# A change to a kernel

A Trainium2 kernel in Tile. Each change is traced through the code before it is run; then its result is given, and at the end why.

## The inputs

The reference program's inputs, by name, type and shape:

~~~text
L0_attn_hidden_states: float32 [16, 256, 128]
L0_attn_Wq: float32 [128, 128]
L0_attn_Wk: float32 [128, 128]
L0_attn_Wv: float32 [128, 128]
L0_attn_conv_q: float32 [128, 4]
L0_attn_conv_k: float32 [128, 4]
L0_attn_conv_v: float32 [128, 4]
L0_attn_Wb: float32 [4, 128]
L0_attn_Wmix: float32 [4, 128]
L0_attn_norm_w: float32 [32]
L0_attn_Wo: float32 [128, 128]
L0_ffn_Wq: float32 [128, 128]
L0_ffn_bq: float32 [128]
L0_ffn_Wk: float32 [128, 128]
L0_ffn_bk: float32 [128]
L0_ffn_Wv: float32 [128, 128]
L0_ffn_bv: float32 [128]
L0_ffn_Wo: float32 [128, 128]
L0_ffn_bo: float32 [128]
L0_ffn_gW: float32 [128, 8]
L0_ffn_gb: float32 [8]
L0_ffn_W1: float32 [8, 128, 256]
L0_ffn_b1: float32 [8, 256]
L0_ffn_W2: float32 [8, 256, 128]
L0_ffn_b2: float32 [8, 128]
L0_ffn_ln1_g: float32 [128]
L0_ffn_ln1_b: float32 [128]
L0_ffn_ln2_g: float32 [128]
L0_ffn_ln2_b: float32 [128]
L1_attn_w_in: float32 [128, 512]
L1_attn_conv_w: float32 [256, 1, 4]
L1_attn_conv_b: float32 [256]
L1_attn_w_B: float32 [256, 16]
L1_attn_w_C: float32 [16, 256]
L1_attn_w_out: float32 [256, 128]
L1_ffn_Wg: float32 [8, 128]
L1_ffn_W1: float32 [8, 256, 128]
L1_ffn_W2: float32 [8, 128, 256]
L1_ffn_W3: float32 [8, 256, 128]
L2_attn_w1: float32 [128, 128]
L2_attn_w2: float32 [128, 128]
L2_attn_v: float32 [128, 1]
L2_ffn_centroids: float32 [8, 128]
L2_ffn_ln_g: float32 [128]
L2_ffn_ln_b: float32 [128]
L2_ffn_w1: float32 [8, 128, 512]
L2_ffn_b1: float32 [8, 512]
L2_ffn_w2: float32 [8, 512, 128]
L2_ffn_b2: float32 [8, 128]
L3_attn_pos_embed: float32 [4, 256, 128]
L3_attn_W_Q: float32 [16, 128, 64]
L3_attn_b_Q: float32 [16, 64]
L3_attn_W_K: float32 [16, 128, 64]
L3_attn_b_K: float32 [16, 64]
L3_attn_W_V: float32 [16, 128, 64]
L3_attn_b_V: float32 [16, 64]
L3_attn_W_O: float32 [16, 64, 128]
L3_attn_b_O: float32 [128]
L3_ffn_gate_w: float32 [6, 128]
L3_ffn_gate_b: float32 [6]
L3_ffn_ew1: float32 [6, 128, 128]
L3_ffn_ew2: float32 [6, 128, 128]
L3_ffn_ew3: float32 [6, 128, 128]
L3_ffn_fc1: float32 [128, 128]
L3_ffn_fc2: float32 [128, 128]
L3_ffn_fc3: float32 [128, 128]
~~~

## The kernel

This version passes the check below. Parts that the changes do not touch are left out, as marked.

~~~python
from contextlib import ExitStack, contextmanager
import numpy as np
import concourse.bass as bass
import concourse.tile as tile
from concourse import mybir
from concourse.ap import dram_disjoint_views
FP = mybir.dt.float32
FR = mybir.dt.float32r
HP = mybir.dt.float16
I32 = mybir.dt.int32
AF = mybir.ActivationFunctionType
ALU = mybir.AluOpType
# ... lines 13 to 17 left out
NTL = NT // P
# ... lines 19 to 22 left out
def _consts():
# ... lines 24 to 34 left out
    c["utri"] = np.triu(np.ones((P, P), np.float32), 1)
# ... lines 36 to 122 left out
class Ctx:
    pass
def rsqrt(K, pool, x, n, eps, scale=1.0, tag="rs"):
# ... lines 126 to 138 left out
def load(K, pool, name, shape=None, eng=None, tag=None):
# ... lines 140 to 147 left out
def load_split(K, pool, name, scale=WS, cols=None):
# ... lines 149 to 159 left out
def split(K, pool, t, name, scale=WS, out=None):
# ... lines 161 to 167 left out
def mm3(K, out, l, r, start=True, stop=True, place=False):
# ... lines 169 to 176 left out
def bank(K, lane=None):
    K.turn += 1
    if lane is None:
        lane = K.lane[K.turn % len(K.lane)]
    return K.ps.tile([P, 512], FP, name=f"ps{lane}", bufs=K.banks[lane])
@contextmanager
def lane(K, *lanes):
    old, K.lane = K.lane, lanes
    yield
    K.lane = old
def lanes(K, es, *n):
    K.ps = es.enter_context(K.tc.tile_pool(name=f"psum{K.turn}", bufs=1, space=PSUM))
    K.banks, K.lane = n, (0, 1)
# ... lines 190 to 212 left out
def x_normal(K, out, x, ln, blk, eng=0):
# ... lines 214 to 220 left out
def ln_rows(K, wk, x, g, b, tag, eng=None):
# ... lines 222 to 227 left out
def transposed_parts(K, pool, x, tag, bufs=None, place=False):
    nc = K.nc
    n = x.shape[1]
    ps = bank(K)[:, : 128 * n]
# ... lines 232 to 248 left out
class Dispatch:
    def __init__(self, K, es, E, name):
        nc = K.nc
        self.K, self.E = K, E
# ... lines 253 to 258 left out
        self.run = p.tile([P, E], FP, name=name + "_run")
        nc.gpsimd.memset(self.run, 0.0)
        self.pos = p.tile([P, NTL, 2], I32, name=name + "_pos")
        self.w = p.tile([P, NTL, 2], FP, name=name + "_w")
        self.ex = p.tile([P, 2, NTL], FP, name=name + "_e")
# ... lines 264 to 268 left out
    def scatter(self, rows, idx):
        self.K.nc.gpsimd.indirect_dma_start(
            out=self.views[self.nv], out_offset=bass.IndirectOffsetOnAxis(ap=idx, axis=0), in_=rows, in_offset=None
# ... lines 272 to 274 left out
        K, wk = self.K, self.wk
# ... lines 276 to 290 left out
    def place(self, blk, sel, rows):
        K, wk, E = self.K, self.wk, self.E
# ... lines 293 to 295 left out
        ps = bank(K)
        n = 4 * E
        bf = both.rearrange("p j e -> p (j e)")
        nc.tensor.matmul(ps[:, 0:n], K.utri, bf, start=True, stop=True)
# ... lines 300 to 303 left out
        nc.vector.tensor_tensor(base[:, 0], self.run, self.ecap, ALU.add)
        for j in range(4):
            nc.vector.tensor_tensor(base[:, j + 1], base[:, j], tot[:, j], ALU.add)
        nc.vector.tensor_tensor(self.run, base[:, 4], self.ecap, ALU.subtract)
# ... lines 308 to 313 left out
        nc.vector.tensor_reduce(self.ex[:, :, js], pf, AX.X, ALU.add)
# ... lines 315 to 321 left out
    def table(self, wk):
        K, E = self.K, self.E
        nc = K.nc
        tf = wk.tile([P, E, 2], FP, name="tailf")
        nc.vector.tensor_tensor(
            tf, self.etail.rearrange("p (e h) -> p e h", h=2), self.run.unsqueeze(2).to_broadcast([P, E, 2]), ALU.add
# ... lines 328 to 336 left out
        nc.vector.tensor_scalar(ni, self.run, 255.0, None, ALU.add)
# ... lines 338 to 366 left out
        exf = self.ex.rearrange("p s j -> p (s j)").unsqueeze(2).to_broadcast([P, n, E])
# ... lines 368 to 385 left out
        K = self.K
# ... lines 387 to 401 left out
class Delta:
# ... lines 403 to 405 left out
        self.K = K
# ... lines 407 to 439 left out
    def prepare(self, half, xn, G):
        K, wk = self.K, self.wk
# ... lines 442 to 448 left out
        for i in range(3):
# ... lines 450 to 460 left out
            yield
        kT, vT = acts[1:]
        ps = bank(K)
        mm3(K, ps, self.bm, parts(xn))
        th = wk.tile([P, 512], FP, name="thb")
        nc.scalar.activation(th, ps, AF.Tanh, scale=0.5 / WS)
# ... lines 467 to 470 left out
        yield
# ... lines 472 to 481 left out
        yield
# ... lines 483 to 486 left out
        yield
        for b in range(2):
# ... lines 489 to 499 left out
            yield
# ... lines 501 to 506 left out
            yield
# ... lines 508 to 512 left out
            yield
    def solve(self, G):
        K, wk = self.K, self.wk
# ... lines 516 to 518 left out
        for j in range(1, 31):
# ... lines 520 to 525 left out
            if j % 2 == 0:
                yield
        nc.vector.transpose(G.AT, A)
    def product(self, blocks, eng, rhs):
        K = self.K
        d = self.bd()
        bd_expand(K, eng, d, blocks)
        ps = bank(K).rearrange("p (n c) -> p n c", c=64)
# ... lines 534 to 536 left out
    def finish1(self, G, F):
        K, wk = self.K, self.wk
# ... lines 539 to 545 left out
        ps = self.product(G.AT[:, :, cs].rearrange("p i n -> p n i"), nc.scalar, vk)
        F.uw = wk.tile([P, 8, 2, 32], FP, name="uw", bufs=2)
        nc.scalar.activation(F.uw.rearrange("p n a i -> p (n a i)"), ps.rearrange("p n c -> p (n c)"), AF.Copy)
        yield
    def finish2(self, G, F):
        K, wk = self.K, self.wk
        nc = K.nc
        ps = self.product(F.kH, nc.vector, F.uw)
# ... lines 554 to 561 left out
        yield
    def finish3(self, G, F):
        K, wk = self.K, self.wk
        nc = K.nc
        ps = self.product(F.QK, nc.scalar, F.uw)
# ... lines 567 to 574 left out
        yield
# ... lines 576 to 578 left out
        for n in range(1, 7):
# ... lines 580 to 582 left out
            yield
        ps = bank(K, 5)[:, :224].rearrange("p (n v) -> p n v", n=7)
# ... lines 585 to 587 left out
        yield
    def finish5(self, G, F):
        K, wk = self.K, self.wk
# ... lines 591 to 596 left out
        yield
# ... lines 598 to 605 left out
        yield
    def finish6(self, G, F):
        K, wk = self.K, self.wk
        nc = K.nc
        oT = F.oT
        ps = bank(K, 5)
# ... lines 612 to 616 left out
        yield
    def begin(self, G, XNT):
        K, wk = self.K, self.wk
# ... lines 620 to 622 left out
        for half in range(2):
# ... lines 624 to 627 left out
            yield from self.prepare(half, xn, G)
        yield from self.solve(G)
    def finish(self, G):
        F = [Ctx() for _ in range(4)]
# ... lines 632 to 634 left out
        for t in range(4 + len(stages) - 1):
            for i in reversed(range(len(stages))):
                if 0 <= t - i < 4:
                    yield from stages[i](G, F[t - i])
    def run(self, XNT):
        G = [Ctx() for _ in range(4)]
        for g in range(4):
            G[g].g = g
            yield from self.begin(G[g], XNT)
            if g:
                yield from self.finish(G[g - 1])
        yield from self.finish(G[3])
def in_place(K, i):
    if K.mark:
        K.tc.add_manual_dep(i.ins, K.mark, K.after, reason="keeps its place beside other work")
class Beside:
    def __init__(self, K, pieces, lane):
        self.K, self.pieces, self.lane, self.n, self.done = K, pieces, lane, 0, False
    def until(self, n):
        while self.n < n and not self.done:
            with lane(self.K, self.lane):
                self.done = next(self.pieces, self) is self
            self.n += 1
class Attn0:
    def __init__(self, K, es, vec):
        nc = K.nc
        self.K = K
# ... lines 662 to 700 left out
    def project(self, C, blk, side):
        K, wk = self.K, self.wk
        nc = K.nc
        ps = bank(K)
        mm3(K, ps, (self.q, self.k)[side], parts(C.xn))
# ... lines 706 to 713 left out
    def queries(self, C, blk):
        K = self.K
        C.q = self.wk.tile([P, 4, 512], HP, name="stk")
        for r in range(4):
            K.nc.sync.dma_start(C.q[32 * r : 32 * r + 32], self.stacks(blk, 0)[:, :, r, :])
    def values(self, b, xn):
        K = self.K
# ... lines 721 to 733 left out
    def step(self, n, ev, at, Q, z):
        K, wk = self.K, self.wk
        nc = K.nc
        b, half = n // 2 % 2, n % 2
        S = Ctx()
# ... lines 739 to 762 left out
        def exps(g, r):
# ... lines 764 to 769 left out
            K.mark = nc.scalar.activation(pt, ps, AF.Exp, scale=1.0 / (WS * WS)).ins.name
# ... lines 771 to 807 left out
        K, wk = self.K, self.wk
# ... lines 809 to 816 left out
    def run(self, enter, first, done, beside):
        K, wk = self.K, self.wk
        plan = []
        def ev(t, f, on=1):
            plan.append((t, len(plan), f, on))
        for blk in range(NB):
            C = Ctx()
            C.z = {}
            def start(C=C, blk=blk):
                C.xn, C.xr = first(blk)
            t0 = 32 * blk
            ev(12 * blk - 25, lambda blk=blk: enter(blk))
            ev(t0 - 22, start)
            for side in (1, 0):
                ev(t0 - 20 - side, lambda C=C, blk=blk, side=side: self.project(C, blk, side))
            ev(t0 - 14, lambda C=C, blk=blk: self.queries(C, blk))
            for b in range(2):
                def vals(C=C, b=b):
                    self.values(b, C.xn)
                    C.z[b] = wk.tile([P, 2, P], FP, name="z")
                ev(t0 + 16 * b + 4.2, vals)
                for half in range(2):
                    self.step(4 * blk + 2 * b + half, ev, t0 + 16 * b + 8 * half, lambda C=C: C.q, lambda C=C, b=b: C.z[b])
                ev(t0 + 16 * b + 22, lambda C=C, b=b: self.out(b, C.z[b], C.xr))
            ev(t0 + 40, lambda C=C, blk=blk: done(blk, C.xr), 4)
        for t, _, f, on in sorted(plan, key=lambda e: e[:2]):
            beside(t)
            with lane(K, on):
                f()
    def gates(self, blk, dsp, x1, keep):
        K, wk = self.K, self.wk
# ... lines 848 to 885 left out
def l0_experts(K, es, dsp, dr):
# ... lines 887 to 893 left out
    T = [Ctx() for _ in range(MT)]
    n = dr.n
    def enter(t):
        dr.until(n + 4 * t)
        T[t].xt = transposed_parts(K, wk, dsp.tile(wk, t), "ext")
    def hidden(t):
# ... lines 900 to 907 left out
        for f in range(2):
            K.mark = nc.scalar.activation(
                hT[:, f, :], hp[:, 256 * f : 256 * f + 256], AF.Relu, bias=b1[:, bass.ds(ea + f, 1)], scale=1.0 / WS
            ).ins.name
# ... lines 912 to 926 left out
def layer0(K, stages):
    nc, tc = K.nc, K.tc
    xd = K.ap["x"]
    XNT = K.nc.dram_tensor("xnt0_d", [NB, P, 1024], HP, kind="Internal").ap()
# ... lines 931 to 933 left out
    with ExitStack() as es:
# ... lines 935 to 943 left out
        with lane(K, 0):
            with ExitStack() as ea:
# ... lines 946 to 964 left out
                dr = Beside(K, dl.run(XNT), 3)
                if "nodelta" in stages:
                    dr.done = True
                at.run(enter, first, done, lambda t: dr.until((t - 10) * 0.9))
            with ExitStack() as ee, lane(K, 0, 1):
# ... lines 970 to 972 left out
        with lane(K, 0):
            for blk in range(NB):
                rows = K.X[:, 4 * blk : 4 * blk + 4, :]
                nc.sync.dma_start(rows, blk_rows(KD, blk))
                dr.until(dr.n + 12)
# ... lines 978 to 980 left out
        dr.until(10000)
# ... lines 982 to 1003 left out
def onehot_slots(K, wk, lo, hi, name="oh"):
# ... lines 1005 to 1011 left out
def l1_route(K, st, wk, XNT, mx):
# ... lines 1013 to 1015 left out
    ps = bank(K)
# ... lines 1017 to 1022 left out
    ps = bank(K)
# ... lines 1024 to 1044 left out
    def search(v, first, rounds, tag):
        base = st.tile([P, 1], FP, name=tag)
        nc.vector.memset(base, first)
        for r in reversed(range(rounds)):
# ... lines 1049 to 1062 left out
            K.mark = nc.tensor.matmul(ps[:, 0:4], same, cv, start=True, stop=True).ins.name
            mx.until(mx.n + 1)
# ... lines 1065 to 1084 left out
    ps = bank(K)
# ... lines 1086 to 1091 left out
    ps = bank(K)
# ... lines 1093 to 1096 left out
    M = st.tile([P, E], FP, name="maxp")
# ... lines 1098 to 1103 left out
    C, _, _ = prefix(K, st, wk, eq, E, "pe")
    nc.vector.tensor_tensor(C, C, bc(R[:, 1]), ALU.is_le)
    nc.vector.tensor_tensor(C, C, eq, ALU.mult)
    nc.vector.tensor_tensor(sel, sel, C, ALU.add)
    C, lo, hi = prefix(K, st, wk, sel, E, "ps")
    idx = st.tile([P, E, 4], I32, name="idx1")
    slots(K, st, wk, C, lo, hi, E, idx, "s1")
    return idx, M
def prefix(K, st, wk, x, E, tag):
    nc = K.nc
    C = st.tile([P, E, 32], FP, name=tag + "C")
    nc.vector.tensor_tensor_scan(
        C.rearrange("p e w -> p (e w)"), K.carry[:, 0 : 32 * E], x.rearrange("p e w -> p (e w)"), 0.0, ALU.mult, ALU.add
    )
    t16 = wk.tile([P, E], HP, name=tag + "t")
    nc.vector.tensor_copy(t16, C[:, :, 31])
    ps = bank(K)
    nc.tensor.matmul(ps[:, 0:E], K.utri, t16, start=True, stop=True)
    lo = st.tile([P, E], FP, name=tag + "lo")
    nc.vector.tensor_copy(lo, ps[:, 0:E])
    nc.vector.tensor_tensor(C, C, lo.unsqueeze(2).to_broadcast([P, E, 32]), ALU.add)
    hi = st.tile([P, E], FP, name=tag + "hi")
    nc.vector.tensor_copy(hi, C[:, :, 31])
    return C, lo, hi
def slots(K, st, wk, C, lo, hi, E, idx, tag):
    nc = K.nc
    R = st.tile([P, E, 33], HP, name=tag + "R")
    nc.vector.tensor_copy(R[:, :, 0:32], C)
    nc.vector.tensor_copy(R[:, :, 32:33], K.pix.unsqueeze(1).to_broadcast([P, E, 1]))
    for e0 in range(0, E, 2):
        ps = bank(K)
# ... lines 1135 to 1146 left out
        nc.vector.scalar_tensor_tensor(idx[:, es], cw[:, :, :, 32], 32.0, n, ALU.mult, ALU.add)
def l1_mixer(K, wp, wk, XNT, S):
# ... lines 1149 to 1176 left out
    yield
    H = []
    for half in range(2):
        xcs = []
        for c in range(4):
            blk = 2 * c + half
            xc = wk.tile([P, 2, 512], FP, name="xc", bufs=4)
            for ch in range(2):
# ... lines 1185 to 1193 left out
                yield
# ... lines 1195 to 1205 left out
    for blk in range(NB):
        c, half = blk // 2, blk % 2
        yz = wk.tile([P, 2, 512], FP, name="yz")
        for ch in range(2):
# ... lines 1210 to 1214 left out
            yield
# ... lines 1216 to 1225 left out
    yield
def l1_experts(K, wp, wk, idx, M, XND, YD, mx):
# ... lines 1228 to 1234 left out
    for e in range(8):
        G = wk.tile([P, 4, D], FP, name="G", bufs=3)
        for t in range(4):
            nc.gpsimd.indirect_dma_start(out=G[:, t, :], out_offset=None, in_=XND, in_offset=bass.IndirectOffsetOnAxis(ap=idx[:, e, t : t + 1], axis=0))
# ... lines 1239 to 1242 left out
        ex = wk.tile([P, 4], FP, name="ex")
        zs = wk.tile([P, 1], FP, name="zs")
        nc.scalar.activation(ex, sp[:, 0:32].rearrange("p (t e) -> p t e", e=8)[:, :, e], AF.Exp, bias=nM[:, e : e + 1], scale=1.0 / WS, accum_out=zs)
# ... lines 1246 to 1249 left out
        nc.vector.tensor_scalar(ex, ex, rz, None, ALU.mult)
        hT = wk.tile([P, 2, 512], FP, name="hT1")
        for f in range(2):
# ... lines 1253 to 1257 left out
            K.mark = nc.scalar.activation(th, h1, AF.Tanh, scale=0.5 / WS).ins.name
            nc.vector.scalar_tensor_tensor(th, th, 1.0, h1, ALU.add, ALU.mult)
            nc.vector.tensor_tensor(hT[:, f], th, h3, ALU.mult)
            mx.until(mx.n + 1)
# ... lines 1262 to 1264 left out
        for t in range(4):
# ... lines 1266 to 1268 left out
            nc.vector.tensor_scalar(y[:, t], yp[:, s], ex[:, t : t + 1], None, ALU.mult)
            i = nc.gpsimd.indirect_dma_start(
                out=YD[t], out_offset=bass.IndirectOffsetOnAxis(ap=idx[:, e, t : t + 1], axis=0), in_=y[:, t, :], in_offset=None, compute_op=ALU.add
            )
            for o in last:
                K.tc.add_manual_dep(i.ins, o, K.after, reason="adds to the same rows in turn")
            new.append(i.ins.name)
        last = new
def layer1(K, stages):
# ... lines 1278 to 1280 left out
    with ExitStack() as es:
# ... lines 1282 to 1285 left out
        nc.gpsimd.memset(z, 0.0)
        for b in range(NB):
            nc.sync.dma_start(rows_of(YB[512 * b : 512 * b + 512, :]), z.rearrange("p (j d) -> p j d", d=D))
        YD = dram_disjoint_views(YB, 4)
        XNT = st.tile([P, 2, NT], HP, name="XNT1")
        S = nc.dram_tensor("s1_d", [NT, D], FP, kind="Internal").ap()
        for blk in range(NB):
            xb = K.X[:, 4 * blk : 4 * blk + 4, :]
            if blk % 4 == 0:
                ln = x_stats(K, wk, blk)
            xn = wk.tile([P, 4, D], FP, name="xn1")
            x_normal(K, xn, xb, ln, blk, 1)
            nc.sync.dma_start(rows_of(XND[512 * blk : 512 * blk + 512, :]), xn)
            ps = bank(K)
            for j in range(4):
                nc.tensor.transpose(ps[:, 128 * j : 128 * j + 128], xn[:, j, :], K.ident)
            s = slice(512 * blk, 512 * blk + 512)
            nc.scalar.activation(XNT[:, 0, s], ps, AF.Copy)
            nc.vector.tensor_tensor(XNT[:, 1, s], ps, XNT[:, 0, s], ALU.subtract)
        mx = Beside(K, l1_mixer(K, st, wk, XNT, S), 1)
        mx.done = "g1" in stages
        mx.until(6)
        if "s1" not in stages:
            with lane(K, 0):
                idx, M = l1_route(K, st, wk, XNT, mx)
            with lane(K, 0, 2):
                l1_experts(K, st, wk, idx, M, XND, YD, mx)
        mx.until(1000)
        K.mark = None
        for blk in range(NB):
            rows = K.X[:, 4 * blk : 4 * blk + 4, :]
            sb = wk.tile([P, 4, D], FP, name="sb1")
            if "g1" not in stages:
                nc.sync.dma_start(sb, rows_of(S[512 * blk : 512 * blk + 512, :]))
            if "s1" in stages:
                nc.vector.tensor_copy(rows, sb)
                continue
            g = wk.tile([P, 4, D], FP, name="g1", bufs=3)
            nc.sync.dma_start(g, rows_of(YB[512 * blk : 512 * blk + 512, :]))
            silu_half(K, wk, g, g)
            if "g1" in stages:
                nc.vector.tensor_copy(rows, g)
                continue
            nc.vector.tensor_tensor(g, g, sb, ALU.mult)
            nc.gpsimd.tensor_tensor(rows, rows, g, ALU.add)
class Balanced:
    def __init__(self, K, st, wk, S):
        nc = K.nc
        self.K, self.st, self.wk = K, st, wk
        self.dig = load_row(K, st, "dig4", 60)
        self.full = st.tile([P, 32], FP, name="c512")
        nc.gpsimd.memset(self.full, 512.0)
        si = S.bitcast(I32)
        key = st.tile([P, 8, 32], I32, name="key2")
        nc.vector.tensor_scalar(key, si, 31, -(1 << 31), ALU.arith_shift_right, ALU.bitwise_or)
        nc.vector.tensor_tensor(key, key, si, ALU.bitwise_xor)
        h = st.tile([P, 8, 32], I32, name="half2")
        self.hi = st.tile([P, 8, 32], FP, name="hi2")
        self.lo = st.tile([P, 8, 32], FP, name="lo2")
        nc.vector.tensor_scalar(h, key, 16, None, ALU.logical_shift_right)
        nc.vector.tensor_copy(self.hi, h)
        nc.vector.tensor_scalar(key, key, 0xFFFF, None, ALU.bitwise_and)
        nc.vector.tensor_copy(self.lo, key)
    def search(self, v, first, tag, beside):
        K, wk = self.K, self.wk
        nc = K.nc
        base = wk.tile([P, 1], FP, name=tag)
        nc.vector.memset(base, first)
        for r in range(4):
            ge = wk.tile([P, 15, 32], HP, name="ge")
            nc.vector.scalar_tensor_tensor(
                ge,
                v.unsqueeze(1).to_broadcast([P, 15, 32]),
                base,
                self.dig[:, 15 * r : 15 * r + 15].unsqueeze(2).to_broadcast([P, 15, 32]),
                ALU.subtract,
                ALU.is_ge,
            )
            ps = bank(K)[:, 0:120]
            gv = ge.rearrange("p n (a b) -> p a n b", a=4)
# ... lines 1366 to 1372 stand in the diff
            nc.vector.tensor_scalar(cnt, cnt, 511.5, None, ALU.is_ge, ALU.add, accum_out=dg)
            nc.vector.scalar_tensor_tensor(base, dg, 16.0 ** (3 - r), base, ALU.mult, ALU.add)
        return base
    def take(self, e, idx, beside):
        K, wk = self.K, self.wk
        nc = K.nc
        hi, lo = self.hi[:, e], self.lo[:, e]
        sel = wk.tile([P, 1, 32], FP, name="sel2")
        s = sel[:, 0]
        if e == 7:
            nc.vector.tensor_scalar(s, hi, 0.0, None, ALU.is_ge)
        else:
            H = self.search(hi, 0.0, "bh", beside)
            v = wk.tile([P, 32], FP, name="v2")
            t = wk.tile([P, 32], FP, name="t2")
            nc.vector.tensor_scalar(t, hi, H, None, ALU.is_equal)
            nc.vector.scalar_tensor_tensor(v, lo, 1.0, t, ALU.add, ALU.mult)
            nc.vector.tensor_scalar(t, hi, H, 70000.0, ALU.is_gt, ALU.mult)
            nc.vector.tensor_tensor(v, v, t, ALU.add)
            L = self.search(v, 1.0, "bl", beside)
            eq = wk.tile([P, 32], FP, name="eq2")
            n = wk.tile([P, 2], HP, name="n2")
            C = wk.tile([P, 32], FP, name="C2")
            nf = wk.tile([P, 1], FP, name="nf2")
            nc.vector.tensor_scalar(eq, v, L, None, ALU.is_equal)
            nc.vector.tensor_scalar(s, v, L, None, ALU.is_gt, ALU.add, accum_out=nf)
            nc.vector.tensor_copy(n[:, 0:1], nf)
            nc.vector.tensor_tensor_scan(C, K.carry[:, 0:32], eq, 0.0, ALU.mult, ALU.add)
# ... lines 1401 to 1407 stand in the diff
            nc.vector.tensor_tensor(C, C, eq, ALU.mult)
            nc.vector.tensor_tensor(s, s, C, ALU.add)
            rest = self.hi[:, e + 1 :]
            nc.vector.scalar_tensor_tensor(rest, sel.to_broadcast([P, 7 - e, 32]), -1e6, rest, ALU.mult, ALU.add)
        C, lo, hi = prefix(K, wk, wk, sel, 1, "p2")
        slots(K, wk, wk, C, lo, hi, 1, idx, "s2")
class Local:
    def __init__(self, K, es, XN, XNT, S):
        nc = K.nc
        self.K, self.XN, self.XNT, self.S = K, XN, XNT, S
        wp = es.enter_context(K.tc.tile_pool(name="l2a", bufs=1))
        self.wk = es.enter_context(K.tc.tile_pool(name="l2aw", bufs=2))
        self.w = load_split(K, wp, "l2_w12")
        self.v = load(K, wp, "l2_v")
        self.band = load(K, wp, "band")
        self.sel = load(K, wp, "sel16")
        self.pq = []
        for i in range(2):
            p = wp.tile([P, 2, 272], FP, name=f"PT{i}")
            q = wp.tile([P, 2, 288], FP, name=f"QT{i}")
            nc.gpsimd.memset(p[:, :, 0:7], 0.0)
            nc.gpsimd.memset(p[:, :, 263:], 0.0)
            nc.gpsimd.memset(q[:, :, 0:15], 0.0)
            nc.gpsimd.memset(q[:, :, 271:], 0.0)
            self.pq.append((p, q))
    def project(self, blk, B):
        K = self.K
        B.pq = p, q = self.pq[blk % 2]
        xt = parts(self.XNT, slice(512 * blk, 512 * blk + 512))
        for i, dst in enumerate((q[:, :, 15:271], p[:, :, 7:263])):
            ps = bank(K)
            mm3(K, ps, cut(self.w, slice(128 * i, 128 * i + 128)), xt, place=True)
            K.nc.scalar.activation(dst, ps.rearrange("p (b t) -> p b t", b=2), AF.Copy, scale=1.0 / WS)
        yield
    def run(self):
        B = [Ctx() for _ in range(NB)]
        for t in range(NB + 2):
            todo = [f(t - i, B[t - i]) for i, f in ((2, self.mix), (1, self.scores), (0, self.project)) if 0 <= t - i < NB]
            while todo:
                for g in list(todo):
                    if next(g, self) is self:
                        todo.remove(g)
                    else:
                        yield
    def scores(self, blk, B):
        K, wk = self.K, self.wk
        nc = K.nc
        PT, QT = B.pq
        ss = bank(K)
        for b in range(2):
            p = PT[:, b].rearrange("p (k m) -> p m k", m=16).unsqueeze(3).to_broadcast([P, 16, 17, 16])
            q = QT[:, b]
            win = bass.AP(tensor=q.tensor, offset=q.offset, ap=[q.ap[0], [1, 16], [16, 17], [1, 16]])
            for h in range(2):
                A = wk.tile([P, 8, 17, 16], FP, name="A2", bufs=3)
                ms = slice(8 * h, 8 * h + 8)
                nc.gpsimd.tensor_tensor(A, p[:, ms], win[:, ms], ALU.add)
                nc.scalar.activation(A, A, AF.Tanh)
                Af = A.rearrange("p m k i -> p m (k i)")
                for i in range(2):
                    for c in range(4):
                        m = 8 * h + 2 * c + i
                        o = nc.tensor.matmul(
                            ss[32 * c : 32 * c + 32, 256 * b : 256 * b + 256],
                            self.v[:, 2 * h + i],
                            Af[:, m - 8 * h, 15 - m : 271 - m],
                            start=(h == 0 and i == 0),
                            stop=(h == 1 and i == 1),
                            tile_position=(0, 32 * c),
                        )
                        in_place(K, o)
                yield
        B.sc = wk.tile([P, 512], FP, name="sc2")
        nc.scalar.activation(B.sc, ss, AF.Copy)
    def mix(self, blk, B):
        K, wk = self.K, self.wk
        nc = K.nc
        sc = B.sc
        ps = bank(K)
        for j in range(4):
# ... lines 1488 to 1497 left out
        yield
        ps = bank(K)
# ... lines 1500 to 1503 left out
        yield
        ws = bank(K)
        in_place(K, nc.tensor.matmul(ws, self.sel, wT, start=True, stop=True))
        op = bank(K)
        for b in range(2):
            bd = wk.tile([P, 2, 256], FP, name="bd2")
            nc.vector.tensor_tensor(
                bd, ws[:, 256 * b : 256 * b + 256].unsqueeze(1).to_broadcast([P, 2, 256]), self.band.rearrange("p (i t) -> p i t", i=2), ALU.mult
            )
            for t in range(2):
                j = 2 * b + t
                for i in range(2):
                    o = nc.tensor.matmul(
                        op[:, 128 * j : 128 * j + 128], bd[:, i, 128 * t : 128 * t + 128], self.XN[:, 4 * blk + 2 * b + i], start=(i == 0), stop=(i == 1)
                    )
                    in_place(K, o)
            yield
        o = wk.tile([P, 4, D], FP, name="o2")
        nc.vector.tensor_tensor(o, op.rearrange("p (j d) -> p j d", j=4), rz.unsqueeze(2).to_broadcast([P, 4, D]), ALU.mult)
        nc.sync.dma_start(rows_of(self.S[512 * blk : 512 * blk + 512, :]), o)
class Experts2:
    def __init__(self, K, es, ND, gb, gW):
        nc = K.nc
        self.K, self.ND = K, ND
        wp = es.enter_context(K.tc.tile_pool(name="l2e", bufs=1))
        self.wk = es.enter_context(K.tc.tile_pool(name="l2ew", bufs=2))
        self.w1 = tuple(wp.tile([P, 4096], HP, name="l2_w1" + n) for n in ("_hi", "_lo"))
        self.b1 = load(K, wp, "l2_b1")
        ps = bank(K)
        for c in range(8):
            s = slice(512 * c, 512 * c + 512)
            t = K.wtmp.tile([P, 512], FP, name="wtmp")
            nc.sync.dma_start(t, K.ap["l2_w1"][:, s])
            for f in range(4):
                nc.tensor.matmul(ps[:, 4 * c + f : 4 * c + f + 1], t[:, 128 * f : 128 * f + 128], gb[:, 1:2], start=True, stop=True)
            split(K, None, t, None, gW, cut(self.w1, s))
        nc.vector.tensor_tensor(self.b1, self.b1, ps[:, 0:32], ALU.add)
        self.w2 = load(K, wp, "l2_w2")
        self.b2 = load_row(K, wp, "l2_b2", 8 * D)
        nc.gpsimd.tensor_scalar(self.b2, self.b2, 0.5, None, ALU.mult)
        self.YD = nc.dram_tensor("y2_d", [NT, D], FP, kind="Internal").ap()
        self.views = dram_disjoint_views(self.YD, 32)
    def run(self, e, idx):
        K, wk = self.K, self.wk
        nc = K.nc
        G = wk.tile([P, 4, D], FP, name="G2")
        for t in range(4):
            nc.gpsimd.indirect_dma_start(out=G[:, t, :], out_offset=None, in_=self.ND, in_offset=bass.IndirectOffsetOnAxis(ap=idx[:, 0, t : t + 1], axis=0))
        xt = transposed_parts(K, wk, G, "xgt2", place=True)
        yield
        hT = [wk.tile([P, 512], FP, name="hT2", bufs=5) for _ in range(4)]
        for f in range(4):
            hp = bank(K)
            c = 512 * e + 128 * f
            mm3(K, hp, cut(self.w1, slice(c, c + 128)), parts(xt), place=True)
            b1 = self.b1[:, 4 * e + f : 4 * e + f + 1]
            nc.scalar.activation(hT[f], hp, AF.Gelu_apprx_tanh, bias=b1, scale=1.0 / WS)
            yield
        yp = bank(K)
        y = wk.tile([P, 4, D], FP, name="y2")
        for t in range(4):
            s = slice(128 * t, 128 * t + 128)
            for f in range(4):
                in_place(K, nc.tensor.matmul(yp[:, s], hT[f][:, s], self.w2[:, (4 * e + f) * D : (4 * e + f + 1) * D], start=(f == 0), stop=(f == 3)))
            yield
        nc.vector.scalar_tensor_tensor(
            y, yp.rearrange("p (t d) -> p t d", t=4), 0.5, self.b2[:, e * D : (e + 1) * D].unsqueeze(1).to_broadcast([P, 4, D]), ALU.mult, ALU.add
        )
        for t in range(4):
            nc.gpsimd.indirect_dma_start(
                out=self.views[4 * e + t], out_offset=bass.IndirectOffsetOnAxis(ap=idx[:, 0, t : t + 1], axis=0), in_=y[:, t, :], in_offset=None
            )
        yield
def layer2(K, stages):
    nc, tc = K.nc, K.tc
    ND = nc.dram_tensor("nrm2_d", [NT, D], FP, kind="Internal").ap()
    RD = nc.dram_tensor("r2_d", [NTL, P], FP, kind="Internal").ap()
    with ExitStack() as es:
        lanes(K, es, 2, 3, 3)
        st = es.enter_context(tc.tile_pool(name="l2st", bufs=1))
        wk = es.enter_context(tc.tile_pool(name="l2wk", bufs=2))
        XN = st.tile([P, NTL, D], FP, name="XN2")
        XNT = st.tile([P, 2, NT], HP, name="XNT2")
        S = nc.dram_tensor("s2_d", [NT, D], FP, kind="Internal").ap()
# ... lines 1588 to 1593 stand in the diff
            xb = K.X[:, js, :]
            if blk % 4 == 0:
                r, m, mv = x_stats(K, wk, blk)
                v = wk.tile([P, 16], FP, name="lxw")
                nc.vector.tensor_tensor(v, mv[:, :, 1], r, ALU.mult)
                nc.vector.tensor_tensor(v, v, r, ALU.mult)
                r2 = rsqrt(K, wk, v, 16, 1e-5, tag="ly")
                nc.vector.tensor_copy(R2[:, 4 * blk : 4 * blk + 16], r2)
                rr, mm = (wk.tile([P, 16], FP, name="lx" + n) for n in "ab")
                nc.vector.tensor_tensor(rr, r, r2, ALU.mult)
                nc.vector.tensor_tensor(mm, m, r2, ALU.mult)
            xn = XN[:, js, :]
            x_normal(K, xn, xb, (r, m), blk, 1)
            nm = wk.tile([P, 4, D], FP, name="nm2")
            x_normal(K, nm, xb, (rr, mm), blk, 1)
            nc.sync.dma_start(rows_of(ND[512 * blk : 512 * blk + 512, :]), nm)
            ps = bank(K)
            for j in range(4):
                nc.tensor.transpose(ps[:, 128 * j : 128 * j + 128], xn[:, j, :], K.ident)
            s = slice(512 * blk, 512 * blk + 512)
            nc.scalar.activation(XNT[:, 0, s], ps, AF.Copy)
            nc.vector.tensor_tensor(XNT[:, 1, s], ps, XNT[:, 0, s], ALU.subtract)
        ps = bank(K)[0:NTL, 0:P]
        nc.tensor.transpose(ps, R2, K.ident)
        rT = st.tile([NTL, P], FP, name="R2T")
        nc.scalar.activation(rT, ps, AF.Copy)
        nc.sync.dma_start(RD, rT)
        rw = st.tile([P, 32], FP, name="R2W")
        nc.sync.dma_start(rw, RD.rearrange("j (a w) -> (j a) w", w=32))
        cf = load(K, st, "l2_cen")
        cen = split(K, st, cf, "cen2", gW)
        ps = bank(K)
        nc.tensor.matmul(ps[:, 256:264], gb[:, 1:2].to_broadcast([P, P]), cf, start=True, stop=True)
        cb = st.tile([P, 8], FP, name="cenb")
        nc.scalar.activation(cb, ps[:, 256:264], AF.Copy, scale=WS)
        for w in range(32):
            mm3(K, ps[:, 8 * w : 8 * w + 8], (XNT[:, 0, w::32], XNT[:, 1, w::32]), cen)
        S8 = st.tile([P, 8, 32], FP, name="s82")
        nc.vector.tensor_tensor(S8, ps[:, 0:256].rearrange("p (w e) -> p e w", e=8), rw.unsqueeze(1).to_broadcast([P, 8, 32]), ALU.mult)
        nc.vector.tensor_tensor(S8, S8, cb.unsqueeze(2).to_broadcast([P, 8, 32]), ALU.add)
        at = Local(K, es, XN, XNT, S)
# ... lines 1635 to 1654 stand in the diff
        for blk in range(NB):
            js = slice(4 * blk, 4 * blk + 4)
            rows = K.X[:, js, :]
            sb = wk.tile([P, 4, D], FP, name="sb2")
            if "g2" not in stages:
                nc.sync.dma_start(sb, rows_of(S[512 * blk : 512 * blk + 512, :]))
            if "s2" in stages:
                nc.vector.tensor_copy(rows, sb)
                continue
            g = wk.tile([P, 4, D], FP, name="g2")
            nc.sync.dma_start(g, rows_of(ex.YD[512 * blk : 512 * blk + 512, :]))
            nc.vector.scalar_tensor_tensor(g, XN[:, js], 0.5, g, ALU.mult, ALU.add)
            silu_half(K, wk, g, g)
            if "g2" in stages:
                nc.vector.tensor_copy(rows, g)
                continue
            nc.vector.tensor_tensor(g, g, sb, ALU.mult)
            nc.gpsimd.tensor_tensor(rows, rows, g, ALU.add)
class Heads:
    def __init__(self, K, es, SD):
        nc = K.nc
        self.K, self.SD = K, SD
        wp = es.enter_context(K.tc.tile_pool(name="l3a", bufs=1))
        self.wk = es.enter_context(K.tc.tile_pool(name="l3aw", bufs=2))
        self.wq, self.wk_, self.wv = (load_split(K, wp, "l3_w" + n) for n in "qkv")
        self.b = load(K, wp, "l3_bqk")
        nc.gpsimd.tensor_scalar(self.b, self.b, WS, None, ALU.mult)
        bv = load(K, wp, "l3_bv")
        self.wo = load(K, wp, "l3_wo")
        bo = load_row(K, wp, "l3_bo", D)
        ps = bank(K)
        for c in range(8):
            nc.tensor.matmul(ps[:, 0:D], bv[:, c : c + 1].to_broadcast([P, P]), self.wo[:, c * D : (c + 1) * D], start=(c == 0), stop=(c == 7))
        self.bo = wp.tile([P, D], FP, name="l3_bo_t")
        nc.vector.tensor_tensor(self.bo, ps[:, 0:D], bo, ALU.add)
        up = load(K, wp, "up")
        self.up = wp.tile([P, P], HP, name="up16")
        nc.gpsimd.tensor_copy(self.up, up)
        self.big = wp.tile([P, P], HP, name="big16")
        nc.gpsimd.tensor_scalar(self.big, K.ident, 60000.0, None, ALU.mult)
        sp = load(K, wp, "spread")
        self.spread = wp.tile([P, 2, P], HP, name="spread16")
        nc.gpsimd.tensor_copy(self.spread.rearrange("p i q -> p (i q)"), sp)
        self.kpad = []
        for i in range(4):
            t = wp.tile([P, 2, 2, 2, 256], HP, name=f"kp{i}")
            nc.gpsimd.memset(t, 0.0)
            self.kpad.append(t)
        self.rz = []
        for i in range(3):
            t = wp.tile([P, 2, P], FP, name=f"rz3_{i}")
            nc.gpsimd.memset(t, 0.0)
            self.rz.append(t)
        self.n = 0
    def keys(self, c, xn):
        K, wk = self.K, self.wk
        nc = K.nc
        s = slice(128 * c, 128 * c + 128)
        q, k = (wk.tile([P, 2, 512], HP, name=n + "3", bufs=4 if n == "q" else 2) for n in "qk")
        for t, w, b in ((q, self.wq, self.b[:, c : c + 1]), (k, self.wk_, self.b[:, 8 + c : 9 + c])):
            ps = bank(K)
            mm3(K, ps, cut(w, s), parts(xn))
            nc.scalar.activation(t[:, 0], ps, AF.Identity, bias=b)
            nc.vector.scalar_tensor_tensor(t[:, 1], ps, b, t[:, 0], ALU.add, ALU.subtract)
        kp = self.kpad[self.n % 4]
        self.n += 1
        for h in range(2):
            r = slice(64 * h, 64 * h + 64)
            nc.sync.dma_start(kp[r, :, h].rearrange("p a b t -> p a (b t)"), k[r])
        return q, kp
    def values(self, xn, b):
        K, wk = self.K, self.wk
        V = wk.tile([P, 2, 1024], FP, name="V3")
        for kt in range(2):
            s = slice(256 * b + 128 * kt, 256 * b + 128 * kt + 128)
            for i in range(2):
                ps = bank(K)
                mm3(K, ps, parts(xn, s), cut(self.wv, slice(512 * i, 512 * i + 512)))
                K.nc.scalar.activation(V[:, kt, 512 * i : 512 * i + 512], ps, AF.Copy, scale=1.0 / WS)
        return V
    def scores(self, q, kp, b, rz, i):
        K, wk = self.K, self.wk
        nc = K.nc
        s1, s0 = bank(K), bank(K)
        for qt, ps in ((1, s1), (0, s0)):
# ... lines 1740 to 1748 left out
        for qt, ps, o in ((1, s1, 0), (0, s0, 512)):
# ... lines 1750 to 1758 left out
        K, wk = self.K, self.wk
# ... lines 1760 to 1773 left out
        K, wk = self.K, self.wk
# ... lines 1775 to 1805 left out
        K, wk = self.K, self.wk
# ... lines 1807 to 1814 left out
    def run(self, XNT):
        K = self.K
        groups = [(blk, g, b) for blk in range(NB) for g in range(4) for b in range(2)]
        qk, V, Z, todo = {}, {}, {}, []
        for n, (blk, g, b) in enumerate(groups):
            if b == 0:
                for bb, gg in ((blk, g), divmod(4 * blk + g + 1, 4)):
                    if (bb, gg) not in qk and bb < NB:
                        qk[bb, gg] = [self.keys(2 * gg + i, XNT[:, bb]) for i in range(2)]
            if g == 0:
                V[b] = self.values(XNT[:, blk], b)
                Z[b] = self.wk.tile([P, 8, 256], FP, name="Z3")
            rz = self.rz[n % 3]
            pts = []
            for i in range(2):
                E = self.scores(*qk[blk, g][i], b, rz, i)
                for f in todo:
                    f()
                todo = [lambda E=E, pts=pts: pts.append(self.turned(E))]
            last = lambda g=g, V=V[b], pts=pts, rz=rz, Z=Z[b]: self.mix(g, V, pts, rz, Z)
            todo.append(last)
            if g == 3:
                todo.append(lambda t=512 * blk + 256 * b, Z=Z[b]: self.out(t, Z))
        for f in todo:
            f()
# ... lines 1840 to 1850 left out
        self.K, self.dsp, self.ZD = K, dsp, ZD
# ... lines 1852 to 1862 left out
        K, wk, dsp = self.K, self.wk, self.dsp
# ... lines 1864 to 1886 left out
        K, wk = self.K, self.wk
# ... lines 1888 to 1900 left out
        K, wk, dsp = self.K, self.wk, self.dsp
# ... lines 1902 to 1919 left out
def layer3(K, stages):
    nc, tc = K.nc, K.tc
    SD = nc.dram_tensor("s3_d", [NT, D], FP, kind="Internal").ap()
    with ExitStack() as es:
# ... lines 1924 to 1926 left out
        XNT = st.tile([P, NB, 2, 512], HP, name="XNT3")
        ZD = nc.dram_tensor("z3_d", [NT, D], FP, kind="Internal").ap()
        dsp = Dispatch(K, es, 6, "mo3")
        ex = Experts3(K, es, dsp, ZD)
        at = Heads(K, es, SD)
        with lane(K, 0):
            for blk in range(NB):
# ... lines 1934 to 1942 left out
                if "s3" not in stages:
                    ex.gates(blk, xn, XNT[:, blk])
                    ex.shared(blk, XNT[:, blk])
            if "s3" not in stages:
                ex.experts()
        if "g3" not in stages:
            with lane(K, 1):
                at.run(XNT)
# ... lines 1951 to 1968 left out
def program(tc, nc, stages=(), **ap):
    K = Ctx()
    K.tc, K.nc, K.ap = tc, nc, ap
    with ExitStack() as es:
        cst = es.enter_context(tc.tile_pool(name="cst", bufs=1))
        K.turn = 0
        K.mark = None
        K.after = mybir.DependencyInfo(mybir.DependencyClass.Sync, mybir.DependencyReason.DATA)
        K.wtmp = es.enter_context(tc.tile_pool(name="wtmp", bufs=2))
        def open_x():
            K.X = es.enter_context(tc.tile_pool(name="xp", bufs=1, side="right")).tile([P, NTL, D], FP, name="X")
        K.open_x = open_x
        K.ident = load(K, cst, "ident")
        K.iota = load(K, cst, "iota")
        K.mtix = load(K, cst, "mtix")
        u = load(K, cst, "utri")
        K.utri = cst.tile([P, P], HP, name="utri16")
        nc.gpsimd.tensor_copy(K.utri, u)
        K.ones16 = cst.tile([P, P], HP, name="ones16")
        nc.gpsimd.memset(K.ones16, 1.0)
        K.ones32 = cst.tile([P, P], FP, name="ones32")
        nc.gpsimd.memset(K.ones32, 1.0)
        K.slot16 = cst.tile([P, 512], HP, name="slot16")
# ... lines 1992 to 1994 left out
        K.slotp = load(K, cst, "slotp")
        K.pix = load(K, cst, "pix")
        K.carry = cst.tile([P, 256], FP, name="carry")
# ... lines 1998 to 2012 left out
def kernel(**inputs):
    import concourse.bacc as bacc
    from concourse.bass_utils import run_bass_kernel_spmd
# ... lines 2016 to 2023 left out
~~~

## The check

Each version is built for the chip and then run in the instruction-level simulator with its race detector on. The run must end, and the outputs must be finite and agree with the reference within bounds. A version can fail by a data race, a semaphore race, a deadlock, NaN or inf, wrong values, a read of memory that it has not written, or a refusal by the build. The simulator fills memory that was never written with NaN and refuses most reads of bytes that still belong to an earlier tile. Tile gives a tile its slot at its first write; tiles of one tag take their slots in the order in which the code first writes them, while other ready work may be reordered; a deadlock over slots is found when the kernel is built.

## Change 1, to the kernel above

~~~diff
--- before.py
+++ after.py
@@ -1366,7 +1366,8 @@
             for a in range(4):
                 i = nc.tensor.matmul(ps, K.ones16, gv[:, a], start=(a == 0), stop=(a == 3))
             K.mark = i.ins.name
-            beside()
+            if r or tag == "bh":
+                beside()
             cnt = wk.tile([P, 15], FP, name="cnt2")
             nc.vector.tensor_reduce(cnt, ps.rearrange("p (n b) -> p n b", b=8), AX.X, ALU.add)
             dg = wk.tile([P, 1], FP, name="dg2")
@@ -1401,7 +1402,8 @@
             nc.vector.tensor_copy(n[:, 1:2], C[:, 31:32])
             ps = bank(K)
             nc.tensor.matmul(ps[:, 0:1], K.ones16, n[:, 0:1], start=True, stop=False)
-            nc.tensor.matmul(ps[:, 0:1], K.utri, n[:, 1:2], start=False, stop=True)
+            K.mark = nc.tensor.matmul(ps[:, 0:1], K.utri, n[:, 1:2], start=False, stop=True).ins.name
+            beside()
             q = wk.tile([P, 1], FP, name="q2")
             nc.vector.tensor_copy(q, ps[:, 0:1])
             nc.vector.scalar_tensor_tensor(C, C, q, self.full, ALU.add, ALU.is_le)
@@ -1588,6 +1590,7 @@
         gb = load(K, st, "l2_gb")
         gW = st.tile([P, 1], FP, name="gW2")
         nc.gpsimd.tensor_scalar(gW, gb[:, 0:1], WS, None, ALU.mult)
+        K.lane = 0, 2
         R2 = st.tile([P, NTL], FP, name="R2")
         for blk in range(NB):
             js = slice(4 * blk, 4 * blk + 4)
@@ -1635,20 +1638,25 @@
         ex = Experts2(K, es, ND, gb, gW)
         da = Beside(K, at.run(), 1)
         da.done = "g2" in stages
+        PRE, RA, RX = 10, 1.2, 1.3
+        da.until(PRE)
         if "s2" not in stages:
             with lane(K, 0):
                 bal = Balanced(K, st, wk, S8)
                 idx = [st.tile([P, 1, 4], I32, name=f"idx2_{e}") for e in range(8)]
-                dx = None
+                def run():
+                    for e in range(8):
+                        yield from ex.run(e, idx[e])
+                dx = Beside(K, run(), 2)
+                C = Ctx()
+                C.n, C.e = 0, 0
                 def beside():
-                    da.until(da.n + 1)
-                    if dx:
-                        dx.until(dx.n + 1)
+                    C.n += 1
+                    da.until(PRE + RA * C.n)
+                    dx.until(min(10 * C.e, RX * (C.n - 8)))
                 for e in range(8):
                     bal.take(e, idx[e], beside)
-                    if dx:
-                        dx.until(100)
-                    dx = Beside(K, ex.run(e, idx[e]), 2)
+                    C.e = e + 1
                 dx.until(100)
         da.until(1000)
         K.mark = None
~~~

### Trace

Step 1. Hunks in order.
- Hunk 1 (`search`): `beside()` becomes conditional on `if r or tag == "bh"`. It touches no buffer itself; it moves where side work is issued.
- Hunk 2 (`take`): `K.mark` is set from the `K.utri` matmul into `ps[:, 0:1]`, and a `beside()` is added before `q` reads `ps`.
- Hunk 3 (`layer2`): `K.lane = 0, 2` replaces the (0, 1) set by `lanes`. PSUM tags ps0 (2 bufs) and ps2 (3 bufs) serve the setup.
- Hunk 4: `da.until(PRE)` is issued early. One generator `run()` covers all eight experts under a single `dx`. Counters `C.n` and `C.e` bound the pace. Tags ps1, ps2, the pools l2aw and l2ew, and `idx[e]` are affected in order of issue.

Step 2. Hunk 1 and the count of calls. For e = 0..6, `search` with "bh" calls `beside` for r = 0, 1, 2, 3, which is four. "bl" calls it for r = 1, 2, 3, which is three. Hunk 2 adds one, so a take makes 8 calls. For e = 7 the branch is `is_ge` against 0.0, with no search and no call. The total is 56. `K.mark` at r = 0 of "bl" is still set but not used before r = 1 overwrites it, which only drops an edge.

Step 3. Can expert e start before `idx[e]` is written in code? Pieces of `Experts2.run`: one yield after `xt`, four in the f loop, four in the t loop, one after the scatters, making 10. Nothing follows the tenth yield, so the 10th `next` ends the body and the 11th enters expert e + 1.
- First trips: C.e = 0, C.n = 1..8. `min(0, 1.3 * (C.n - 8))` is at most 0, and `while self.n < n` does not run.
- e = 1: C.e = 1, C.n = 9..16. The targets are 1.3, 2.6, 3.9, up to 10.4 cut to 10. At C.n = 15 the target is 9.1, so n goes from 8 to 10 through 9; 10 is not below 9.1 and it stops. The bound 10 * C.e is an integer, so n never passes it.
- Middle, e = 3: C.n = 25..32 with C.e = 3. The targets go from 22.1 to min(30, 31.2) = 30. Expert 2 ends, and expert 3 is not entered.
- Last, e = 6: C.n = 56, C.e = 6, min(60, 62.4) = 60. Experts 0 to 5 are issued. Then `take(7)` writes `idx[7]`, and `dx.until(100)` issues pieces 61 to 80 and meets the end on the 81st.
`C.e = e + 1` follows `bal.take(e, ...)`, so each gather comes after the `slots` write of its index tile. That closes the question.

Step 4. Names. `run()` uses its own `e`, and closes over `ex` and `idx`, both bound before the first `next`. `C` is a fresh `Ctx` with both fields set before any call. `dx` is used only inside the same `if`. `PRE`, `RA` and `RX` are bound above. `self.pieces` is a generator, and `next(self.pieces, self) is self` ends it cleanly.

Step 5. Hunk 2: is `ps` safe across the new `beside()`? `ps` was taken under `with lane(K, 0)`, so its tag is ps0. `beside` runs `da` under lane 1 and `dx` under lane 2, and `lane` restores `K.lane` to (0,) afterward. No ps0 tile is taken between the matmul and `nc.vector.tensor_copy(q, ps[:, 0:1])`. Both matmuls of the accumulation group are issued before `beside`, start=True then start=False, and side work sits in other banks. The Trainium skill's page on PSUM says the `has_written` bits are cleared over one bank only, so no other group's clear reaches this one. The sum is safe.

Step 6. The new mark. `.ins.name` is taken from a tensor matmul as in `search`, where `K.mark = i.ins.name`. `in_place` orders later `da` and `dx` matmuls after it. Does that matmul wait on any of them? Its inputs are `K.utri` and `n`, filled from `nf` and `C`, tiles of l2wk. `da` uses l2aw and `dx` l2ew. The ps0 slot it needs is freed by `search`'s reduces, none of which touch ps1 or ps2. All edges run forward in the code, so no cycle forms.

Step 7. `da.until(10)` before `Balanced`. `K.mark` is None here: `layer1` sets `K.mark = None`, and nothing printed in `layer2` sets it before; `if K.mark` skips the edge. What do the first pieces read? `project` reads `self.w` and `self.XNT`, and `scores` reads `self.v` and the padded p and q tiles memset in `Local.__init__`. XN and XNT are filled for all 8 blocks by the loop above, so every byte read has a writer earlier in code.

Step 8. Slots of ps1, 3 bufs. Only `da` takes them now, since setup moved to ps2. Within `at.run` the order of pieces is set by `todo`, not by the target of `until`, so faster pacing does not change the sequence of first writes. At a steady t the held tile is `ss` of `scores`; `project` tiles are freed by the Copy in the same piece. `ws` and `op` of `mix` are held together, reaching three with `ss`. Is a fourth demanded meanwhile? `todo` order is mix, scores, project. At round 3, mix takes `ws` and `op`, scores ends by writing `B.sc` in its third `next`, which comes after mix's third and before its fourth. Project has finished by its second `next`. Does `ws` of that round come while a third other tile is held? Earlier `mix` tiles are read in lines left out (1488 to 1503), so their last readers are unseen; the sequence is not altered by any hunk, since a different target only moves whole pieces against lanes 0 and 2.

Step 9. Pieces of `da`: project 1, scores 2, mix 4, so 56 yields over 8 blocks. Target 10 + 1.2 * C.n reaches 57 at C.n = 40, where it finishes; later calls see `done`. The final `da.until(1000)` is harmless, so every block of S is written before the tail reads S.

Step 10. Slots of ps2 and l2ew. Setup alternates ps0 and ps2 through `K.turn % 2`. Each setup tile is read in code before two more are taken; the gate `ps` is read into S8 and `Experts2`'s `ps` into `self.b1` before `dx` begins. In `dx`, experts are serial: hT2 needs 4 of 5 slots, and the next expert's second tile waits on readers already issued by the t loop. G2 and y2 have two slots and are consumed in the same expert. No later reader is needed to free an earlier writer.

Step 11. `K.lane = 0, 2` persists past `layer2`. `lanes` reassigns `K.lane = n, (0, 1)`'s second part along with a new pool; `layer3`'s call stands in lines left out, but `layer2`'s pool is entered on its own `es` and closes with it. The final loop of `layer2` takes no printed bank.

Step 12. Output. `self.views[4 * e + t]` with e = 0..7 still covers all 32 views once; arithmetic is untouched. The tail reads `ex.YD` after `dx.until(100)`.

Step 13. The riskiest access is the gather through `idx[:, 0, t : t + 1]` by a generator that now spans experts. It is closed by `dx.until(min(10 * C.e, RX * (C.n - 8)))` with ten yields per expert. No fault was met on the printed lines; the forecast is a pass, with the residual doubt in slot pressure behind the unseen `mix` lines.

Verdict before the run: it passes the check (chance of passing: 94 in 100).

### Result

The version passed the check.

## Why change 1 passed

A near version read memory that it had not written, or went out of bounds:

~~~text
RuntimeError: Attempt to read data for sbuf tensor idx2_1_15098 (id: 2205) accessed memory that's potentially conflicting with
  - SP_12656 (line 1021, 
~~~

From that version to this one:

~~~diff
--- before.py
+++ after.py
@@ -1654,5 +1654,5 @@
                     C.n += 1
                     da.until(PRE + RA * C.n)
-                    dx.until(min(11 * C.e, RX * (C.n - 8)))
+                    dx.until(min(10 * C.e, RX * (C.n - 8)))
                 for e in range(8):
                     bal.take(e, idx[e], beside)
~~~

The order that could most easily break is between a take's write of `idx[e]` and the gather in `Experts2.run` that reads it. One generator now walks all experts, so only a count holds expert e + 1 back.

The rule comes from the code. `run` has ten yields per expert: one after `xt`, four in the f loop, four in the t loop and one after the scatters. Pieces 1 to 10 are expert 0, and piece 11 enters expert 1 and issues its gathers through `idx[1]`.

During `take(1)`, C.e is 1. At C.n = 15 the target is 9.1, and `dx` reaches n = 10. At C.n = 16, the new `beside()` ahead of `q`, `RX * (C.n - 8)` is 10.4. With `11 * C.e` the minimum is 10.4, so a further piece runs before `slots` writes `idx[1]`. With `10 * C.e` it is 10, and the loop stops.

The near version's message names `idx2_1_15098`, which is that tile, and calls the read potentially conflicting with `SP_12656`. Likely the tile had no slot write yet and its bytes were still those of an earlier tile, `SP_12656`. `C.e = e + 1` comes after `bal.take`, so the bound of ten per finished take keeps every gather behind its index write.

On a chip. No chip run of this version is shown, and a pass in the simulator leaves that open.

The trace in hindsight. The forecast was right, and step 3 decided it: its ten pieces per expert and its stop at 10 are the very count that the near version broke.

Step 9 is false in "scores 2", in "56 yields" and in "reaches 57 at C.n = 40, where it finishes". The `yield` of `scores` stands in the h loop inside the b loop, so it has four, and the printed yields are 9 per block and 72 in all. At C.n = 51 the target is 71.2 and n reaches 72; at C.n = 52 it is 72.4, and the 73rd `next` ends `da`. Nothing depends on it, since `da.until(1000)` would finish the work in any case.

Step 8 is false for the same reason where `scores` ends "in its third `next`", before the fourth of `mix`. It writes `B.sc` in its fifth, after the fifth of `mix`, so `ss` stays held beside `ws` and `op` until `mix` has ended. The three slots of ps1 still sufficed.

Step 8 left the unseen `mix` lines open, and step 11 the call in `layer3`. The pass settles for this version that the build found no slot deadlock and that the later layers ran under the check.

To carry over. When one generator replaces a separate one per item and is paced by a count, count its yields per item and check that the bound for finished items cannot admit the next item's first piece before its input is written, at the call where the pace first exceeds that bound.
